# A change to a kernel

A Trainium2 kernel in raw Bass. Each change is traced through the code before it is run; then its result is given, and at the end why.

## The inputs

From the reference program:

~~~python
kernel_name = 'mk_seq_postln_d1_jaxref_r8_bf8921'
_drawn_inputs = setup_inputs
def setup_inputs(seed: int=0):
    np.random.seed(seed)
    _w = jnp.asarray
    def _L0_attn_setup():
        import jax, jax.numpy as jnp
        import numpy as np
        DIM = 128
        HEADS = 16
        DIM_HEAD = 64
        key = jax.random.key(seed)
        ks = jax.random.split(key, 6)
        inner = HEADS * DIM_HEAD
        s = lambda fan_in: 1.0 / np.sqrt(fan_in)
        return {'x': jax.random.normal(ks[0], (4, 512, DIM), dtype=jnp.float32), 'W_qkv': jax.random.normal(ks[1], (DIM, inner * 3), dtype=jnp.float32) * s(DIM), 'W_f': jax.random.normal(ks[2], (DIM_HEAD, DIM_HEAD), dtype=jnp.float32) * s(DIM_HEAD), 'b_f': jax.random.normal(ks[3], (DIM_HEAD,), dtype=jnp.float32) * 0.01, 'W_out': jax.random.normal(ks[4], (inner, DIM), dtype=jnp.float32) * s(inner), 'b_out': jax.random.normal(ks[5], (DIM,), dtype=jnp.float32) * 0.01}
    _L0_attn_in = _L0_attn_setup()
    def _L0_ffn_setup():
        import jax, jax.numpy as jnp
        import numpy as np
        NUM_EXPERTS = 8
        TOP_K = 2
        key = jax.random.key(seed)
        ks = jax.random.split(key, 6)
        B, S, D, F = (2, 256, 128, 512)
        E = NUM_EXPERTS
        sd = 1.0 / np.sqrt(D)
        sf = 1.0 / np.sqrt(F)
        return {'x': jax.random.normal(ks[0], (B, S, D), dtype=jnp.float32), 'gate_w': jax.random.normal(ks[1], (E, D), dtype=jnp.float32) * sd, 'w1': jax.random.uniform(ks[2], (F, E, D), dtype=jnp.float32, minval=-sd, maxval=sd), 'b1': jax.random.uniform(ks[3], (E, F), dtype=jnp.float32, minval=-sd, maxval=sd), 'w2': jax.random.uniform(ks[4], (D, E, F), dtype=jnp.float32, minval=-sf, maxval=sf), 'b2': jax.random.uniform(ks[5], (E, D), dtype=jnp.float32, minval=-sf, maxval=sf)}
    _L0_ffn_in = _L0_ffn_setup()
    _d = {'L0_attn_x': _L0_attn_in['x'], 'L0_attn_W_qkv': _L0_attn_in['W_qkv'], 'L0_attn_W_f': _L0_attn_in['W_f'], 'L0_attn_b_f': _L0_attn_in['b_f'], 'L0_attn_W_out': _L0_attn_in['W_out'], 'L0_attn_b_out': _L0_attn_in['b_out'], 'L0_ffn_gate_w': _L0_ffn_in['gate_w'], 'L0_ffn_w1': _L0_ffn_in['w1'], 'L0_ffn_b1': _L0_ffn_in['b1'], 'L0_ffn_w2': _L0_ffn_in['w2'], 'L0_ffn_b2': _L0_ffn_in['b2']}
    _x0 = _d['L0_attn_x']
    _d['L0_attn_x'] = jax.random.normal(jax.random.fold_in(jax.random.key(seed), 1), (8, 512, 128), dtype=_x0.dtype)
    del _x0
    return _d
def setup_inputs(seed=0):
    import zlib
    import numpy as np
    out = dict(_drawn_inputs(seed))
    spreads = {}
    factors = {'L0_attn_b_f': 8.0, 'L0_attn_b_out': 4.464, 'L0_ffn_b1': 7.025, 'L0_ffn_b2': 4.959}
    for name, (base, spread) in spreads.items():
        noise = np.random.default_rng([zlib.crc32(name.encode()), seed]).standard_normal(out[name].shape)
        drawn = base * np.exp(spread * noise) if base else spread * noise
        out[name] = jnp.asarray(drawn.astype(out[name].dtype))
    for name, factor in factors.items():
        out[name] = (out[name] * factor).astype(out[name].dtype)
    return out
~~~

## The kernel

This version passes the check below. Parts that the changes do not touch are left out, as marked.

~~~python
from contextlib import ExitStack
import numpy as np
import concourse.bass as bass
from concourse import mybir
ALU = mybir.AluOpType
ACT = mybir.ActivationFunctionType
AX_X = mybir.AxisListType.X
F32 = mybir.dt.float32
F32R = mybir.dt.float32r
BF16 = mybir.dt.bfloat16
I32 = mybir.dt.int32
U32 = mybir.dt.uint32
ds = bass.ds
P = 128
D = 128
B, S = 8, 512
N = B * S
TILES = S // P
H, DH = 16, 64
HD = H * DH
CH = HD // P
E, F = 8, 512
FC = F // P
TOPK = 2
PIECES = TILES * TOPK
BLK = 256
NBLK = (N * TOPK + E * (BLK - 1)) // BLK
REGION = N + BLK
SAFE = 6
EARLY = -(-(SAFE * S * TOPK - E * (BLK - 1)) // BLK)
LATE = NBLK - EARLY
ERAS = (4, SAFE, B - 1, B)
def whole(batches):
# ... lines 34 to 41 stand in the diff
XS_ROWS = E * REGION + BLK
NOWHERE = E * REGION
LN_EPS = 1e-5
NORM_EPS = 1e-6
RSQRT_SEED = float(0x5F3759DF)
SLOTS = 6
ROW_SLOTS = 10
KT_SLOTS = 4
W_ROW = 2 * F + FC + D
SPLIT_AT = {1: ((0, 2), (1, 5)), **{b: ((b, 3),) for b in range(2, B)}}
W_SLOTS = 8
_C = {}
_at = 0
for _name, _n in (("ident", P), ("tri", P), ("ones", P), ("mask", CH * 32), ("iota", E), ("dest", B * TILES * TOPK),
                  ("first", E), ("block", NBLK), ("step", 16), ("turn", len(ERAS) * E), ("take", 2), ("spread", HD)):
    _C[_name] = (_at, _at + _n)
    _at += _n
C_COLS = _at
QUAD = 32
def shape_constants():
    c = np.zeros((P, C_COLS), np.float32)
    def put(name, value):
        lo, hi = _C[name]
# ... lines 65 to 84 left out
def program(nc, x, xT, wqkvT, wf, bf, wout, bout, gwT, w12, consts, out):
    ctx = ExitStack()
    with ctx:
        def sb(name, shape, dt=F32):
            return ctx.enter_context(nc.sbuf_tensor(name, shape, dt))
        def pb(name, shape, dt=F32):
            return ctx.enter_context(nc.psum_tensor(name, shape, dt))
        def sem(name):
            return ctx.enter_context(nc.semaphore(name))
# ... lines 94 to 96 left out
        cst = sb("cst", [P, _C["spread"][0]])
        def con(name, rows=P):
            lo, hi = _C[name]
            return cst[0:rows, lo:hi]
# ... lines 101 to 123 left out
        bout_col = sb("bout_col", [P, 1])
        gw = sb("gw", [P, E])
        gwc = sb("gwc", [P, E])
        ones_b = sb("ones_b", [P, P], BF16)
        tri_b = sb("tri_b", [P, P], BF16)
        ksd = sb("ksd", [P, CH, QUAD])
        rn = sb("rn", [P, 2, S])
        r_hi, r_rest = sb("r_hi", [P, S], F32R), sb("r_rest", [P, S])
        spread = sb("spread", [P, CH, P], F32R)
# ... lines 133 to 145 left out
        rank = sb("rank", [P, TILES, E])
        picked = sb("picked", [P, TILES, TOPK, E])
        posf = sb("posf", [P, TILES, TOPK])
# ... lines 149 to 155 stand in the diff
        taken = sb("taken", [1, 1 + 2 * E])
        share = sb("share", [1, 2 * E])
        left = sb("left", [1, len(ERAS) * E])
        at_row = sb("at_row", [1, len(ERAS) * E])
        jump = sb("jump", [1, len(ERAS) * E])
        endi = sb("endi", [1, E], I32)
        past = [sb(f"past{i}", [1, LATE * len(ERAS) * E]) for i in range(2)]
        tab = sb("tab", [1, 3, NBLK])
        tabi = sb("tabi", [1, 2, NBLK], I32)
        wqkvT_sb = q_act[:, :, :].rearrange("p c s -> p (c s)")[:, 0:3 * HD].rearrange("p (c d) -> p c d", d=D)
# ... lines 166 to 172 left out
        hT = [q_space[:, v * FC * BLK:(v + 1) * FC * BLK].rearrange("p (c s) -> p c s", c=FC) for v in range(2)]
        yrow = [q_space[:, 2 * FC * BLK + 2 * u * D:2 * FC * BLK + 2 * (u + 1) * D].rearrange("p (c d) -> p c d", d=D) for u in range(SLOTS)]
        xrow = [space[:, 2 * u * ROW:2 * (u + 1) * ROW].rearrange("p (c d) -> p c d", d=ROW)
# ... lines 176 to 179 left out
        b2_bc = [w[:, None, 2 * F + FC:].broadcast_to([P, 2, D]) for w in w_raw]
        w2_all = x_raw[:, :, :].rearrange("p c d -> p (c d)")
        x1_space = x1[:, :, :].rearrange("p c d -> p (c d)")
        pair = [space[:, i * TILES * TOPK * D:(i + 1) * TILES * TOPK * D].rearrange("p (t k d) -> p t k d", k=TOPK, d=D)
                for space, i in ((x1_space, 0), (x1_space, 1), (x1_space, 2), (x1_space, 3), (qn_space, 0), (qn_space, 1), (vo, 0), (vo, 1))]
        psA = pb("psA", [P, 2, 1024])
        psG = pb("psG", [P, 2, 512])
# ... lines 187 to 190 left out
        psO_z = psO[:, :].rearrange("p (t d) -> p t d", d=D)
        psS_c = psS[:, TILES * E:(2 * TILES + 1) * E].rearrange("p (t e) -> p t e", e=E)
        psX2 = [psG[:, 0, 0:BLK], psO[:, 0:BLK]]
        psH = [psA[:, v, :].rearrange("p (c s) -> p c s", c=FC) for v in range(2)]
# ... lines 195 to 200 stand in the diff
            sem(n) for n in ("in_ident", "in_bf", "in_c", "in_fold", "in_x0", "in_x", "in_small"))
        cleared, zero_ready, filled = (sem(n) for n in ("cleared", "zero_ready", "filled"))
        cast, fold_pe, fold_hi, fold_lo, mean_pe, gwc_ready = (
            sem(n) for n in ("cast", "fold_pe", "fold_hi", "fold_lo", "mean_pe", "gwc_ready"))
        xT_h, xT_l, x_h, x_l = (sem(n) for n in ("xT_h", "xT_l", "x_h", "x_l"))
        kT_pe, kT_done, kr_pe, k_h, k_l, q_pe, q_done, g_pe, g_done, m_pe, m_first, m_second = (
            sem(n) for n in ("kT_pe", "kT_done", "kr_pe", "k_h", "k_l", "q_pe", "q_done", "g_pe", "g_done", "m_pe", "m_first", "m_second"))
        ksum_done, ks_done, n_pe, n_step, qn_done, o_pe, zT_done = (
            sem(n) for n in ("ksum_done", "ks_done", "n_pe", "n_step", "qn_done", "o_pe", "zT_done"))
        z_pe, l_pe, c_pe, st_step, ln_step, x1_done, route, exp_done, table = (
            sem(n) for n in ("z_pe", "l_pe", "c_pe", "st_step", "ln_step", "x1_done", "route", "exp_done", "table"))
        e_x, e_w, e_out = ([sem(f"{n}{u}") for u in range(ROW_SLOTS)] for n in ("e_x", "e_w", "e_out"))
        e_T, e_Th, e_Tl, e_up, e_gelu, e_down, e_y0, e_y1, e_y = (
            sem(n) for n in ("e_T", "e_Th", "e_Tl", "e_up", "e_gelu", "e_down", "e_y0", "e_y1", "e_y"))
        in_w1 = [sem(f"in_w1_{i}") for i in range(2)]
        w1_h, w1_l = sem("w1_h"), sem("w1_l")
        w1_out = [sem(f"w1_out{i}") for i in range(2)]
        wb_in, w2_in = sem("wb_in"), sem("w2_in")
        in_xr0, in_fold_q, in_fold_v, tab_step = (sem(n) for n in ("in_xr0", "in_fold_q", "in_fold_v", "tab_step"))
        r_h, r_l, bc_pe, in_spread, spread_ready = (sem(n) for n in ("r_h", "r_l", "bc_pe", "in_spread", "spread_ready"))
        warmed, ends, padded, filled_rows = sem("warmed"), sem("ends"), sem("padded"), sem("filled_rows")
        scattered_2 = [sem(f"scattered_{i}") for i in range(2)]
        scattered_last, cleared_row = [sem(f"scattered{o}") for o in (B - 2, B - 1)], sem("cleared_row")
# ... lines 224 to 229 stand in the diff
            def __init__(self, eng, which, done):
                self.eng, self.which, self.n = eng, which, done
            def __call__(self, ins):
                ins.then_inc(self.which, 1)
                self.n = self.n + 1
            def wait(self):
                self.eng.wait_ge(self.which, self.n)
# ... lines 237 to 241 left out
        @block.sync
        def _(sp):
            wqkv_v = wqkvT.rearrange("(c p) d -> p c d", p=P)
# ... lines 245 to 250 stand in the diff
            wout_v = wout.rearrange("(c a p) n -> a p c n", a=2, p=DH)
            for a in range(2):
                sp.dma_start(woutd[DH * a:DH * a + DH, :, a, :], wout_v[a]).then_inc(in_fold_v, 16)
            sp.dma_start(x_raw[:, 0:TILES, :], x_v[:, 0:TILES, :]).then_inc(in_xr0, 16)
            sp.dma_start(spread_raw[:, :, :], consts[:, _C["spread"][0]:C_COLS].rearrange("p (c d) -> p c d", d=P)).then_inc(in_spread, 16)
            sp.dma_start(xT_raw[:, S:N], xT[:, S:]).then_inc(in_x, 16)
            sp.dma_start(x_raw[:, TILES:, :], x_v[:, TILES:, :]).then_inc(in_x, 16)
            sp.wait_ge(zero_ready, 2)
            sp.dma_start(xs[NOWHERE:NOWHERE + BLK, :].rearrange("(p f) c -> p f c", p=P), zeros[:, :, :]).then_inc(filled, 16)
            def load_w1(ex):
                sp.dma_start(w1_raw[ex % 2], w12[ex, :, 0:F]).then_inc(in_w1[ex % 2], 16)
            sp.dma_start(wb[:, :, 2 * F:2 * F + FC], w12[:, :, F:F + FC]).then_inc(wb_in, 16)
            sp.dma_start(wb[:, :, 2 * F + FC:], w12[:, :, F + FC + FC * D:]).then_inc(wb_in, 16)
# ... lines 264 to 272 left out
            sp.dma_start(w2_all.rearrange("p (e n) -> p e n", e=E), w12[:, :, F + FC:F + FC + FC * D].rearrange("e p n -> p e n")).then_inc(w2_in, 16)
# ... lines 274 to 277 left out
            def load_weights(n):
                expert = sp.value_load(tabi[0:1, 0, n:n + 1], min_val=0, max_val=E - 1)
                if n >= W_SLOTS:
                    sp.wait_ge(e_y, n - W_SLOTS + 1)
                sp.dma_start(w_raw[n % W_SLOTS], wb[ds(expert, 1), :, :].rearrange("a p n -> (a p) n")).then_inc(e_w[n % W_SLOTS], 16)
            def load_rows(n):
                first = sp.value_load(tabi[0:1, 1, n:n + 1], min_val=0, max_val=NOWHERE)
# ... lines 285 to 333 left out
        def _(pool):
# ... lines 335 to 347 left out
            low(xT_lo[:, :], xT_raw[:, 0:S], xT_hi[:, :]).then_inc(xT_l, 1)
            for b in range(B + 1):
# ... lines 350 to 357 left out
                        pool.wait_ge(o_pe, CH * (b - 1) + 4)
                    scatter(b - 2, range(TILES, PIECES))
                if b + 1 < B:
# ... lines 361 to 369 stand in the diff
                if 4 <= n < 4 + PIECES:
                    scatter(B - 1, (n - 4,))
                store(n)
        @block.tensor
        def _(pe):
            mm = pe.matmul
            def three(outp, a_hi, a_lo, b_hi, b_lo, start=True, stop=True):
                mm(outp, a_hi, b_hi, start=start, stop=False)
                mm(outp, a_hi, b_lo, start=False, stop=False)
                return mm(outp, a_lo, b_hi, start=False, stop=stop)
            pe.wait_ge(zero_ready, 1)
            for _ in range(10):
                mm(psS[:, 0:P], zeros[:, 0, 0:P], zeros[:, 0, 0:P], start=True, stop=True)
            pe.wait_ge(in_fold, 48)
            for c in range(CH):
                last = mm(psA[:, 1, c * P:(c + 1) * P], wqkvT_sb[:, CH + c, :], wfd[:, :], start=True, stop=True)
                if c % 4 == 3:
                    last.then_inc(fold_pe, 1)
            def fold_queries():
                pe.wait_ge(in_fold_q, 16)
                for c in range(CH):
                    last = mm(psG[:, c // 4, c % 4 * P:(c % 4 + 1) * P], wqkvT_sb[:, c, :], wfd[:, :], start=True, stop=True)
                last.then_inc(fold_pe, 1)
            def gate_mean():
                pe.wait_ge(in_c, 16)
                pe.wait_ge(in_small, 32)
                mm(psS[:, 0:E], con("ones"), gw[:, :], start=True, stop=True).then_inc(mean_pe, 1)
            def fold_values():
                pe.wait_ge(in_fold_v, 48)
                pe.wait_ge(cast, 6)
                for cc in range(CH):
# ... lines 401 to 404 left out
                    last = mm((psO, psS, psG[:, 0, :], psG[:, 1, :])[cc // 2][:, cc % 2 * 256:(cc % 2 + 1) * 256],
# ... lines 406 to 408 left out
            def logits(p):
                pe.wait_ge(zT_done, p + 1)
                pe.wait_ge(route, ROUTE_STEPS * p)
                for j in range(TILES):
                    last = mm(psS_l[:, j, :], zT[:, j * P:(j + 1) * P], gwc[:, :], start=True, stop=True)
                last.then_inc(l_pe, 1)
                for j in range(TILES):
                    last = pe.transpose(psO_z[:, j, :], zT[:, j * P:(j + 1) * P], con("ident"))
                last.then_inc(z_pe, 1)
            def ranks(o):
                pe.wait_ge(route, ROUTE_STEPS * o + HOT_AT)
                mm(psS_c[:, :, :], tri_b[:, :], hot_sum[:, :, :], start=True, stop=False)
                for j in range(TILES):
                    last = mm(psS_c[:, j + 1:, :], ones_b[:, :], hot_sum[:, j:j + 1, :].broadcast_to([P, TILES - j, E]),
                              start=False, stop=j == TILES - 1)
                last.then_inc(c_pe, 1)
            def attention(b):
                cur, prev = b < B, 1 <= b <= B
# ... lines 427 to 436 left out
                def turn_keys(c):
# ... lines 438 to 448 left out
                    for t in range(TILES):
                        at = slice(t * P, (t + 1) * P)
                        last = pe.transpose(bankA[2 + c % 2][:, at], kT[:, (CH * b + c) % KT_SLOTS, at], con("ident"))
# ... lines 452 to 478 left out
                def norms():
# ... lines 480 to 485 left out
                    for c in range(CH):
                        at = slice(c % 4 * QUAD, (c % 4 + 1) * QUAD)
                        last = mm(psG[at, 1, :], ksd[:, c, :], q_act[:, c, :], start=c < 4, stop=c >= 4, tile_position=(0, c % 4 * QUAD))
                    last.then_inc(n_pe, 1)
                def gram(h, tiles):
                    if tiles[0] == 0:
                        if h == 0:
                            pe.wait_ge(x_l, b + 1)
                            pe.wait_ge(k_l, CH * (b + 1))
                            if b == 0:
                                pe.wait_ge(fold_lo, 6)
                        else:
                            pe.wait_ge(n_step, N_STEPS * b + 1)
                    cols = slice(h * 512, (h + 1) * 512)
                    for t in tiles:
                        last = three(psG[:, h, :], x_hi[:, t, :], x_lo[:, t, :], k_hi[:, t, cols], k_lo[:, t, cols],
                                     start=t == 0, stop=t == TILES - 1)
                    if tiles[-1] == TILES - 1:
                        last.then_inc(g_pe, 1)
                def mix(half):
                    pe.wait_ge(g_done, 2 * b + half + 1)
                    for i in range(H // 2):
                        h, a = half * H // 2 + i, i % 2
                        last = mm(bankA[2 + half][a * DH:(a + 1) * DH, i // 2 * D:(i // 2 + 1) * D], gm[:, h * DH:(h + 1) * DH],
                                  vo[:, h * D:(h + 1) * D], start=True, stop=True, tile_position=(0, a * DH))
                    last.then_inc(m_pe, 1)
# ... lines 512 to 516 left out
                for c in range(CH):
# ... lines 518 to 527 left out
                    if prev and c:
                        output(c - 1)
                if prev:
                    output(CH - 1)
                if cur:
                    if b == 0:
                        fold_values()
                    for c in range(CH // 2):
                        queries(c)
                    if prev:
# ... lines 538 to 549 stand in the diff
                attention(b)
            def turn_rows(n):
                pe.wait_ge(e_x[n % ROW_SLOTS], 16 * (n // ROW_SLOTS) + 16)
# ... lines 553 to 556 left out
                for c in range(2):
                    last = pe.transpose(psX2[bank_of(n)][:, c * P:(c + 1) * P], xrow[n % ROW_SLOTS][:, c, 0:D], con("ident"))
                last.then_inc(e_T, 1)
# ... lines 560 to 565 left out
            def first_layer(n):
                v = n % 2
                u = n % W_SLOTS
                pe.wait_ge(e_Tl, n + 1)
                pe.wait_ge(e_w[u], 16 * (n // W_SLOTS) + 16)
                if n >= 2:
                    pe.wait_ge(e_gelu, FC * (n - 1))
                at = slice(v * BLK, (v + 1) * BLK)
                for c in range(FC):
                    three(psH[v][:, c, :], w1_slot[u][:, c * P:(c + 1) * P], w1_slot[u][:, F + c * P:F + (c + 1) * P],
                          xT_hi[:, at], xT_lo[:, at]).then_inc(e_up, 1)
            def second_layer(n, expert):
                v = n % 2
                pe.wait_ge(e_gelu, FC * (n + 1))
                if n >= 1:
# ... lines 581 to 587 stand in the diff
                    turn_rows(n)
                if 1 <= n <= NBLK:
                    first_layer(n - 1)
                if n == 1:
                    logits(B - 1)
                if n >= 2:
                    second_layer(n - 2, expert)
                if 1 <= n <= NBLK:
                    expert = choose(n - 1)
# ... lines 597 to 599 left out
        def _(act):
            def hi(out_, in_, func=ACT.Copy, **kw):
                return act.activation(out_, in_, func, **kw)
            act.wait_ge(cleared, 1)
            for r in (0, DH):
                act.dma_start(wfd[r:r + DH, r:r + DH], wf).then_inc(in_fold, 16)
# ... lines 606 to 614 stand in the diff
            hi(xT_hi[:, :], xT_raw[:, 0:S]).then_inc(xT_h, 1)
            for i in range(2):
                act.wait_ge(fold_pe, i + 1)
                hi(wk_hi[:, i * 512:(i + 1) * 512], psA[:, 1, i * 512:(i + 1) * 512]).then_inc(fold_hi, 1)
# ... lines 619 to 622 left out
            def fill(o):
# ... lines 624 to 626 left out
                hi(rows_2[o % 2][:, :, :, 0:D], x1[:, o * TILES:(o + 1) * TILES, None, :].broadcast_to([P, TILES, TOPK, D]), scale=0.5).then_inc(filled_rows, 1)
            def first_norm(p):
                act.wait_ge(ln_step, LN_STEPS * (p + 1))
                for j in range(TILES):
                    act.activation(x1[:, p * TILES + j, :], psO_z[:, j, :], ACT.Identity,
                                   bias=ln[:, 3, j:j + 1], scale=ln[:, 1, j:j + 1]).then_inc(x1_done, 1)
            def attention(b):
                cur, prev = b < B, 1 <= b <= B
                p = b - 1
                def key(c):
# ... lines 637 to 641 left out
                    hi(kT[:, n % KT_SLOTS, :], bankA[c % 2], ACT.Relu, bias=bf_col[:, 0:1]).then_inc(kT_done, 1)
                def key_hi(c):
# ... lines 644 to 646 left out
                    hi(k_hi[:, :, c * P:(c + 1) * P], bankA[2 + c % 2].rearrange("p (t d) -> p t d", d=P)).then_inc(k_h, 1)
# ... lines 648 to 664 left out
                for c in range(CH):
# ... lines 666 to 669 left out
                    for ex, at in SPLIT_AT.get(b, ()):
                        if c == at:
# ... lines 672 to 674 left out
                            hi(w1_split[ex % 2][:, 0:F], w1_raw[ex % 2]).then_inc(w1_h, 1)
                    if b == 0 and c == 4:
                        act.wait_ge(fold_pe, 3)
                        hi(wq_hi[:, :], psG[:, :, :].rearrange("p a s -> p (a s)")).then_inc(fold_hi, 1)
# ... lines 679 to 683 left out
                if cur:
                    if prev:
                        first_norm(p)
                    if b + 1 < B:
# ... lines 688 to 690 left out
                        hi(xT_hi[:, :], xT_raw[:, (b + 1) * S:(b + 2) * S]).then_inc(xT_h, 1)
                    if prev:
                        exponents(p)
                    for h in range(2):
                        act.wait_ge(g_pe, 2 * b + h + 1)
                        if h == 0:
                            act.wait_ge(m_pe, 2 * b)
# ... lines 698 to 707 stand in the diff
            for b in range(B + 1):
# ... lines 709 to 715 stand in the diff
                    act.activation(pair[g][:, t, 1, :], pair[g][:, t, 0, :], ACT.Identity,
                                   bias=ln[:, 3, i:i + 1], scale=ln[:, 1, i:i + 1]).then_inc(f_norm, 1)
                act.wait_ge(f_norm, TILES * g + some)
                act.dma_start(out_v[:, g * TILES:g * TILES + some, :], pair[g][:, 0:some, 1, :]).then_inc(f_out[g], 16)
            def gelu(n):
                v, u = n % 2, n % W_SLOTS
                act.wait_ge(e_w[u], 16 * (n // W_SLOTS) + 16)
                for c in range(FC):
                    act.wait_ge(e_up, FC * n + c // 2 * 2 + 2)
                    if c == 0 and n >= 2:
                        act.wait_ge(e_down, n - 1)
                    act.activation(hT[v][:, c, :], psH[v][:, c, :], ACT.Gelu_apprx_tanh,
                                   bias=w_raw[u][:, 2 * F + c:2 * F + c + 1]).then_inc(e_gelu, 1)
            for n in range(NBLK + 1):
                if n < NBLK:
                    act.wait_ge(e_T, n + 1)
                    if n >= 2:
                        act.wait_ge(e_up, FC * (n - 1))
                    v = n % 2
                    hi(xT_hi[:, v * BLK:(v + 1) * BLK], psX2[bank_of(n)], scale=2.0).then_inc(e_Th, 1)
# ... lines 736 to 747 left out
        def _(dve):
            def lo(out_, full_, hi_):
                return dve.tensor_tensor(out_, full_, hi_.bitcast(F32), ALU.subtract)
            def norm_steps(step, cols):
                v, y, t, nb = (ln[:, i, cols] for i in range(4))
                step(dve.tensor_scalar(v, mv[:, cols, 1], LN_EPS, None, ALU.add))
                step.wait()
                step(dve.tensor_scalar(y.bitcast(I32), v.bitcast(I32), -0.5, RSQRT_SEED, ALU.mult, ALU.add))
                for _ in range(3):
                    step.wait()
                    step(dve.tensor_tensor(t, y, y, ALU.mult))
                    step.wait()
                    step(dve.scalar_tensor_tensor(t, t, -0.5, v, ALU.mult, ALU.mult))
                    step.wait()
                    step(dve.scalar_tensor_tensor(y, t, 1.5, y, ALU.add, ALU.mult))
                step.wait()
                step(dve.scalar_tensor_tensor(nb, mv[:, cols, 0], -1.0, y, ALU.mult, ALU.mult))
            dve.memset(zeros[:, :, :], 0.0).then_inc(zero_ready, 1)
            dve.wait_ge(zero_ready, 1)
            dve.memset(zeros[:, :, D:D + 1].bitcast(I32), 65535).then_inc(zero_ready, 1)
            for rows_ in rows_2:
                dve.memset(rows_[:, :, :, :], 0.0).then_inc(cast, 1)
            dve.memset(hot_sum[:, :, :], 0.0).then_inc(cast, 1)
            for t_ in (*run, *run_e, taken, jump):
                dve.memset(t_[:, :], 0.0).then_inc(cleared_row, 1)
            dve.wait_ge(cleared_row, 6)
            for i in range(2):
# ... lines 775 to 795 stand in the diff
                    old, new = pair[i % 2], pair[(i + 1) % 2]
                    tb(dve.tensor_tensor(new[:, 16:16 + n], old[:, 16:16 + n], old[:, 16 - by:16 - by + n], ALU.add))
                    tb.wait()
                return pair[len(shifts) % 2]
            def place_blocks(cum, n):
                eras = n // E
                tb(dve.scalar_tensor_tensor(at_row[:, 0:n].rearrange("p (a e) -> p a e", e=E), at_row[:, 0:n].rearrange("p (a e) -> p a e", e=E),
                                            float(BLK), first_[:, None, :].broadcast_to([1, eras, E]), ALU.mult, ALU.add))
                tb.wait()
                tb(dve.tensor_tensor(jump[:, 0:n - 1], at_row[:, 1:n], at_row[:, 0:n - 1], ALU.subtract))
                if eras > 2:
                    tb(dve.tensor_scalar(jump[:, n - 1:n], at_row[:, n - 1:n], -1.0, float(NOWHERE), ALU.mult, ALU.add))
            def gone(cum, n, k):
# ... lines 809 to 811 left out
                tb.wait()
            def summed(to, by, n, k):
                table_, scaled = (past[i][:, 0:n * k].rearrange("p (n k) -> p n k", k=k) for i in range(2))
                tb(dve.tensor_tensor(scaled, table_, by[:, None, 0:k].broadcast_to([1, n, k]), ALU.mult))
                tb.wait()
                tb(dve.tensor_reduce(tab[:, to, 0:n], scaled, AX_X, ALU.add))
                tb.wait()
            def write_table(lo_, n):
                tb(dve.scalar_tensor_tensor(tab[:, 2, 0:n], con("block", 1)[:, 0:n], float(BLK), tab[:, 1, 0:n], ALU.mult, ALU.add))
                tb.wait()
                dve.tensor_copy(tabi[:, 0, lo_:lo_ + n], tab[:, 0, 0:n]).then_inc(table, 1)
                dve.tensor_scalar(tabi[:, 1, lo_:lo_ + n], tab[:, 2, 0:n], at_row[:, 0:1], float(NOWHERE), ALU.add, ALU.min).then_inc(table, 1)
            def early_table(part):
                A, cum = run_e[0], run_e[0]
                if part == 0:
                    tb.wait()
                    tb(dve.tensor_scalar(hist[:, 0, :], hist[:, 2, :], -float(BLK - 1), None, ALU.add))
                    count(0, 3)
                    tb(dve.tensor_tensor(A[:, 16:16 + E], upto[:, 0, :], upto[:, 1, :], ALU.min))
                    tb.wait()
                    tb(dve.tensor_tensor(A[:, 16 + E:16 + 2 * E], upto[:, 0, :], A[:, 16:16 + E], ALU.subtract))
                if part == 1:
                    tb.wait()
                    running(run_e, 2 * E, (1, 2, 4, 8))
                if part == 2:
                    tb(dve.tensor_scalar(at_row[:, 0:E], cum[:, 15:15 + E], -1.0, None, ALU.mult))
                    tb(dve.tensor_tensor(at_row[:, E:2 * E], upto[:, 1, :], cum[:, 15 + E:15 + 2 * E], ALU.subtract))
                    gone(cum, EARLY, 2 * E)
                    place_blocks(cum, 2 * E)
                if part == 3:
                    summed(0, con("turn", 1), EARLY, 2 * E)
                if part == 4:
                    summed(1, jump, EARLY, 2 * E)
                    write_table(0, EARLY)
# ... lines 846 to 873 left out
            class Router:
# ... lines 875 to 885 left out
                def mark(self):
                    step = self.step
                    step.wait()
                    step(dve.tensor_copy(topf[:, :, :], topi[:, :, 0:TOPK]))
                    step.wait()
                    step(dve.tensor_tensor(hot[:, :, :, :].rearrange("p t k e -> p (t k) e"),
                                           con("iota")[:, None, :].broadcast_to([P, TILES * TOPK, E]),
                                           topf[:, :, :].rearrange("p t k -> p (t k)")[:, :, None].broadcast_to([P, TILES * TOPK, E]),
                                           ALU.is_equal))
                    step.wait()
                    step(dve.tensor_tensor(hot_sum[:, 0:TILES, :], hot[:, :, 0, :], hot[:, :, 1, :], ALU.add))
                def weigh(self):
                    step, o = self.step, self.o
                    dve.wait_ge(exp_done, o + 1)
                    step(dve.tensor_reduce(den[:, 0, :], tope[:, :, :], AX_X, ALU.add))
                    step.wait()
                    step(dve.reciprocal(den[:, 1, :], den[:, 0, :]))
                    step.wait()
                    if o >= 2:
                        dve.wait_ge(scattered_2[o % 2], 16 * TILES * TOPK * (o // 2))
                    step(dve.tensor_tensor(rows_2[o % 2][:, :, :, D + 1], tope[:, :, 0:TOPK],
                                           den[:, 1, :][:, :, None].broadcast_to([P, TILES, TOPK]), ALU.mult))
                    step(dve.tensor_copy(rows_2[o % 2][:, :, :, D].bitcast(I32),
                                         con("dest")[:, o * TILES * TOPK:(o + 1) * TILES * TOPK].rearrange("p (t k) -> p t k", k=TOPK)))
                def place(self):
                    step, o = self.step, self.o
                    dve.wait_ge(c_pe, o + 1)
                    step(dve.tensor_tensor(rank[:, :, :], psS_c[:, 0:TILES, :], base[:, None, :].broadcast_to([P, TILES, E]), ALU.add))
                    step.wait()
                    step(dve.tensor_tensor(base[:, :], base[:, :], psS_c[:, TILES, :], ALU.add))
                    step(dve.tensor_tensor(picked[:, :, :, :], hot[:, :, :, :],
                                           rank[:, :, None, :].broadcast_to([P, TILES, TOPK, E]), ALU.mult))
                    step.wait()
                    step(dve.tensor_reduce(posf[:, :, :], picked[:, :, :, :], AX_X, ALU.add))
                    step.wait()
                    step(dve.tensor_copy(pos_2[o % 2][:, :, :], posf[:, :, :]))
                    if o + 1 in ERAS:
                        remember(1 + ERAS.index(o + 1))
            def means(p):
                dve.wait_ge(z_pe, p + 1)
                st = Steps(dve, st_step, ST_STEPS * p)
# ... lines 927 to 931 left out
                st.wait()
            def scale_logits(p):
                norm_steps(Steps(dve, ln_step, LN_STEPS * p), slice(0, TILES))
                dve.wait_ge(ln_step, LN_STEPS * (p + 1))
                dve.wait_ge(l_pe, p + 1)
                dve.tensor_tensor(logit[:, :, :], psS_l, ln[:, 1, 0:TILES][:, :, None].broadcast_to([P, TILES, E]),
                                  ALU.mult).then_inc(route, 1)
# ... lines 939 to 945 stand in the diff
                        dve.wait_ge(o_pe, CH * p + c - 3)
                    dve.tensor_tensor(qn[:, c % 4, :], q_act[:, c, :], psG[:, c % 2, :], ALU.mult).then_inc(qn_done, 1)
                def key_lo(c):
                    dve.wait_ge(k_h, CH * b + c + 1)
                    at = slice(c * P, (c + 1) * P)
                    lo(k_lo[:, :, at], bankA[2 + c % 2].rearrange("p (t d) -> p t d", d=P), k_hi[:, :, at]).then_inc(k_l, 1)
                def column_sums(i):
                    n = CH * b + 2 * i
                    dve.wait_ge(kT_done, n + 2)
# ... lines 955 to 977 stand in the diff
                        dve.scalar_tensor_tensor(gwc[:, :], psS[:, 0:E], -1.0 / D, gw[:, :], ALU.mult, ALU.add).then_inc(gwc_ready, 1)
                        dve.wait_ge(fold_hi, 3)
                        lo(wq_lo[:, :], psG[:, :, :].rearrange("p a s -> p (a s)"), wq_hi[:, :]).then_inc(fold_lo, 1)
                if cur:
                    key_lo(CH - 1)
                if b == 0:
# ... lines 984 to 987 left out
                    dve.tensor_copy(spread[:, :, :], spread_raw[:, :, :]).then_inc(spread_ready, 1)
                if prev:
                    dve.wait_ge(o_pe, CH * b)
                    dve.scalar_tensor_tensor(zT[:, :], psO[:, :], bout_col[:, 0:1], xT_raw[:, p * S:(p + 1) * S],
                                             ALU.add, ALU.add).then_inc(zT_done, 1)
                if cur:
                    dve.wait_ge(ksum_done, CH // 2 * (b + 1))
# ... lines 995 to 1020 stand in the diff
                u, r = n % SLOTS, n % ROW_SLOTS
                dve.wait_ge(e_down, n + 1)
                if n >= SLOTS:
                    dve.wait_ge(e_out[(n - SLOTS) % ROW_SLOTS], 32 * ((n - SLOTS) // ROW_SLOTS + 1))
                dve.tensor_tensor(yrow[u][:, :, :], psY2[bank_of(n)], b2_bc[n % W_SLOTS], ALU.add).then_inc(e_y0, 1)
                dve.wait_ge(e_y0, n + 1)
# ... lines 1027 to 1032 stand in the diff
                dve.tensor_tensor(pair[g][:, at, 0, :], pair[g][:, at, 0, :], pair[g][:, at, 1, :], ALU.add).then_inc(f_sum, 1)
                dve.wait_ge(f_sum, g + 1 + (tiles[0] > 0))
                st = Steps(dve, f_stats, 2 * (g * TILES + tiles[0]))
                for t in tiles:
                    st(dve.bn_stats(stats[:, g * TILES + t, :], pair[g][:, t, 0, :]))
                wait_alone(dve, st.which, st.n)
                for t in tiles:
# ... lines 1040 to 1054 stand in the diff
                if n == 2:
                    last_router.pick()
                if n == 3:
                    last_router.mark()
                if n == 4:
                    last_router.weigh()
                if n == 5:
                    last_router.place()
                    last_router.step.wait()
# ... lines 1064 to 1078 stand in the diff
                                  ALU.mult, ALU.add).then_inc(f_norm_dve, 1)
def kernel(L0_attn_x, L0_attn_W_qkv, L0_attn_W_f, L0_attn_b_f, L0_attn_W_out, L0_attn_b_out,
           L0_ffn_gate_w, L0_ffn_w1, L0_ffn_b1, L0_ffn_w2, L0_ffn_b2):
# ... lines 1082 to 1085 left out
    x = np.asarray(L0_attn_x).reshape(N, D)
    w1 = np.transpose(np.asarray(L0_ffn_w1), (1, 2, 0))
    b1 = np.transpose(np.asarray(L0_ffn_b1).reshape(E, FC, P), (0, 2, 1))
    w2 = np.transpose(np.asarray(L0_ffn_w2).reshape(D, E, FC, P), (1, 3, 2, 0)).reshape(E, P, FC * D)
    b2 = np.broadcast_to(np.asarray(L0_ffn_b2)[:, None, :], (E, P, D))
# ... lines 1091 to 1102 left out
~~~

## The check

Each version is built for the chip and then run in the instruction-level simulator with its race detector on. The run must end, and the outputs must be finite and agree with the reference within bounds. A version can fail by a data race, a semaphore race, a deadlock, NaN or inf, wrong values, a read of memory that it has not written, or a refusal by the build. The simulator fills memory that was never written with NaN and refuses most reads of bytes that still belong to an earlier tile.

## Change 1, to the kernel above

~~~diff
--- before.py
+++ after.py
@@ -34,8 +34,8 @@
     return (batches * S * TOPK + E * (BLK - 1)) // BLK
 NEEDS = [max(EARLY + E, whole(4)) if g < 4 else whole(6) if g < 6 else whole(g + 1) for g in range(B)]
 FETCH = {30: 0, 31: 1, 33: 2, 34: 3, 37: 4, 38: 5}
-STAT_AT = {30: 0, 32: 1, 34: 2, 36: 3, 38: 4, 39: 5, 40: 6}
-CHAIN_AT = {37: ((0, 4),), 40: ((4, 6), (6, 7))}
+STAT_AT = {30: (0,), 32: (1,), 34: (2,), 36: (3,), 38: (4,), 40: (5, 6)}
+CHAIN_AT = {37: (0, 4), 40: (4, 7)}
 NORM_AT = {38: 0}
 PAIRED = 8
 ROW = D + 4
@@ -149,7 +149,7 @@
         pos_2 = [sb(f"pos{i}", [P, TILES, TOPK], I32) for i in range(2)]
         base = sb("base", [P, E])
         hist = sb("hist", [1, 5, E])
-        full = sb("full", [1, 3 * E, 16])
+        whole_i = sb("whole_i", [1, 5, E], I32)
         upto = sb("upto", [1, 5, E])
         run = [sb(f"run{i}", [1, 16 + len(ERAS) * E]) for i in range(2)]
         run_e = [sb(f"run_e{i}", [1, 16 + 2 * E]) for i in range(2)]
@@ -195,6 +195,8 @@
         psY2 = [bank[:, 0:2 * D].rearrange("p (t d) -> p t d", d=D) for bank in (psG[:, 1, :], psS)]
         def bank_of(n):
             return n % 2 if n >= PAIRED else 0
+        def result_at(n, t):
+            return psX2[bank_of(n)][:, 0:D] if n == NBLK - 1 and t else psY2[bank_of(n)][:, t, :]
         def before(n):
             return n if n <= PAIRED else n - 1
         in_ident, in_bf, in_c, in_fold, in_x0, in_x, in_small = (
@@ -224,6 +226,7 @@
         f_in, f_out = ([sem(f"{n}{g}") for g in range(B)] for n in ("f_in", "f_out"))
         f_sum, f_stats, f_ln, f_norm, f_norm_dve = (sem(n) for n in ("f_sum", "f_stats", "f_ln", "f_norm", "f_norm_dve"))
         f_last = [sem(f"f_last{h}") for h in range(2)]
+        e_half = sem("e_half")
         N_STEPS, LN_STEPS, ST_STEPS, ROUTE_STEPS = 3, 12, 2 * TILES, 22
         TOP_AT, HOT_AT = 10, 13
         class Steps:
@@ -245,6 +248,9 @@
             sp.dma_start(wqkvT_sb[:, CH:2 * CH, :], wqkv_v[:, CH:2 * CH, :]).then_inc(in_fold, 16)
             sp.dma_start(xT_raw[:, 0:S], xT[:, 0:S]).then_inc(in_x0, 16)
             sp.dma_start(wqkvT_sb[:, 0:CH, :], wqkv_v[:, 0:CH, :]).then_inc(in_fold_q, 16)
+            sp.dma_start(cst[:, P:], consts[:, P:_C["spread"][0]]).then_inc(in_c, 16)
+            sp.dma_start(gw[:, :], gwT).then_inc(in_small, 16)
+            sp.dma_start(bout_col[:, :], bout.rearrange("(d a) -> d a", a=1)).then_inc(in_small, 16)
             x_v = x.rearrange("(t p) d -> p t d", p=P)
             sp.dma_start(wqkvT_sb[:, 2 * CH:, :], wqkv_v[:, 2 * CH:, :]).then_inc(in_fold_v, 16)
             sp.wait_ge(cleared, 2)
@@ -361,9 +367,9 @@
                     pool.wait_ge(xT_h, b + 2)
                     low(xT_lo[:, :], xT_raw[:, (b + 1) * S:(b + 2) * S], xT_hi[:, :]).then_inc(xT_l, 1)
             def store(n):
-                pool.wait_ge(e_y, n + 1)
                 u, r = n % SLOTS, n % ROW_SLOTS
                 for c in range(2):
+                    pool.wait_ge((e_y1, e_y)[c], n + 1)
                     pool.indirect_dma_start(ys, bass.IndirectOffsetOnAxis(ap=xrow[r][:, c, D:D + 1].bitcast(I32), axis=0),
                                             yrow[u][:, c, :], None, bounds_check=TOPK * N - 1, oob_is_err=False).then_inc(e_out[r], 16)
             for n in range(NBLK):
@@ -538,12 +544,14 @@
                         logits(p)
                     for c in range(CH // 2, CH):
                         queries(c)
-                    gram(0, (0, 1))
+                    ahead = (0, 1) if b < B - 1 else (0,)
+                    gram(0, ahead)
                     norms()
-                    gram(0, (2, 3))
+                    gram(0, range(len(ahead), TILES))
+                    gram(1, (0, 1))
                     if prev:
                         ranks(p)
-                    gram(1, (0, 1, 2, 3))
+                    gram(1, (2, 3))
                     mix(0)
                     mix(1)
             for b in range(B + 1):
@@ -581,7 +589,9 @@
                     pe.wait_ge(e_y0, before(n))
                 for t in range(2):
                     for c in range(FC):
-                        last = mm(psY2[bank_of(n)][:, t, :], hT[v][:, c, t * P:(t + 1) * P], w2_all[:, ds(expert * (FC * D) + c * D, D)], start=c == 0, stop=c == FC - 1)
+                        last = mm(result_at(n, t), hT[v][:, c, t * P:(t + 1) * P], w2_all[:, ds(expert * (FC * D) + c * D, D)], start=c == 0, stop=c == FC - 1)
+                    if n == NBLK - 1 and t == 0:
+                        last.then_inc(e_half, 1)
                 last.then_inc(e_down, 1)
             for n in range(NBLK + 2):
                 if n < NBLK:
@@ -606,9 +616,6 @@
             for r in (0, DH):
                 act.dma_start(bf_col[r:r + DH, :], bf.rearrange("(d a) -> d a", a=1)).then_inc(in_bf, 16)
             act.dma_start(cst[:, 0:P], consts[:, 0:P]).then_inc(in_ident, 16)
-            act.dma_start(cst[:, P:], consts[:, P:_C["spread"][0]]).then_inc(in_c, 16)
-            act.dma_start(gw[:, :], gwT).then_inc(in_small, 16)
-            act.dma_start(bout_col[:, :], bout.rearrange("(d a) -> d a", a=1)).then_inc(in_small, 16)
             act.wait_ge(zero_ready, 1)
             act.activation(warm[:, 0:1], zeros[:, 0, 0:1], ACT.Copy).then_inc(warmed, 1)
             act.wait_ge(in_x0, 16)
@@ -698,10 +705,12 @@
                         hi(gm[:, h * 512:(h + 1) * 512], psG[:, h, :]).then_inc(g_done, 1)
                         if h == 0 and prev:
                             fill(p)
-                    act.wait_ge(n_step, N_STEPS * (b + 1))
                     act.wait_ge(r_l, b)
-                    hi(r_hi[:, :], rn[:, 1, :]).then_inc(r_h, 1)
-                    hi(r_rest[:, :], rn[:, 1, :], scale=con("take")[:, 1:2]).then_inc(r_h, 1)
+                    for h in range(2):
+                        half = slice(h * S // 2, (h + 1) * S // 2)
+                        act.wait_ge(n_step, N_STEPS * b + 2 + h)
+                        hi(r_hi[:, half], rn[:, 1, half]).then_inc(r_h, 1)
+                        hi(r_rest[:, half], rn[:, 1, half], scale=con("take")[:, 1:2]).then_inc(r_h, 1)
                     act.wait_ge(m_pe, 2 * b + 1)
                     act.wait_ge(o_pe, CH * b)
                     hi(mixed[:, 0:CH // 2, :], bankA[2].rearrange("p (c d) -> p c d", d=D)).then_inc(m_first, 1)
@@ -709,7 +718,7 @@
                 attention(b)
             act.activation(warm[:, 1:2], zeros[:, 0, 0:1], ACT.Gelu_apprx_tanh).then_inc(warmed, 1)
             def last_norm(g):
-                act.wait_ge(f_ln, LN_STEPS * (1 if g < 4 else 2 if g < 6 else g - 3))
+                act.wait_ge(f_ln, LN_STEPS * (1 if g < 4 else 2 if g < B - 1 else 3))
                 some = TILES if g < B - 1 else 2
                 for t in range(some):
                     i = g * TILES + t
@@ -775,21 +784,18 @@
                 dve.wait_ge(fold_hi, i + 1)
                 at_ = slice(i * 512, (i + 1) * 512)
                 lo(wk_lo[:, at_], psA[:, 1, at_], wk_hi[:, at_]).then_inc(fold_lo, 1)
-            dve.wait_ge(in_c, 16)
-            dve.wait_ge(in_ident, 16)
-            dve.tensor_copy(ones_b[:, :], con("ones")).then_inc(cast, 1)
-            dve.tensor_copy(tri_b[:, :], con("tri")).then_inc(cast, 1)
-            dve.tensor_copy(base[:, :], con("first")).then_inc(cast, 1)
             first_ = con("first", 1)
             tb = Steps(dve, tab_step, 0)
             def remember(i):
                 tb(dve.tensor_tensor(hist[:, i, :], base[0:1, :], first_, ALU.subtract))
             def count(lo_, n):
                 tb.wait()
-                tb(dve.tensor_tensor(full[:, 0:n * E, :], hist[:, lo_:lo_ + n, :].rearrange("p r e -> p (r e)")[:, :, None].broadcast_to([1, n * E, 16]),
-                                     con("step", 1)[:, None, :].broadcast_to([1, n * E, 16]), ALU.is_gt))
+                rows_ = slice(lo_, lo_ + n)
+                tb(dve.tensor_scalar(whole_i[:, rows_, :], hist[:, rows_, :], float(BLK - 1), None, ALU.add))
                 tb.wait()
-                tb(dve.tensor_reduce(upto[:, lo_:lo_ + n, :].rearrange("p r e -> p (r e)"), full[:, 0:n * E, :], AX_X, ALU.add))
+                tb(dve.tensor_scalar(whole_i[:, rows_, :], whole_i[:, rows_, :], 8, None, ALU.logical_shift_right))
+                tb.wait()
+                tb(dve.tensor_copy(upto[:, rows_, :], whole_i[:, rows_, :]))
                 tb.wait()
             def running(pair, n, shifts):
                 for i, by in enumerate(shifts):
@@ -939,7 +945,7 @@
             def attention(b):
                 cur, prev = b < B, 1 <= b <= B
                 p = b - 1
-                router = Router(p)
+                router = routers[p] if cur and prev else None
                 def normalise(c):
                     dve.wait_ge(bc_pe, CH * p + c + 1)
                     if c >= 4:
@@ -955,23 +961,35 @@
                     if i == 0:
                         dve.wait_ge(ks_done, b)
                     dve.tensor_reduce(ksum[:, 2 * i:2 * i + 2], kT[:, n % KT_SLOTS:n % KT_SLOTS + 2, :], AX_X, ALU.add).then_inc(ksum_done, 1)
-                def mixed_second():
+                def mixed_second(b):
                     dve.wait_ge(m_pe, 2 * b + 2)
                     dve.wait_ge(o_pe, CH * b)
                     dve.tensor_copy(mixed[:, CH // 2:, :], bankA[3].rearrange("p (c d) -> p c d", d=D)).then_inc(m_second, 1)
                 for c in range(CH):
                     if prev:
                         normalise(c)
+                    if b == B and c == 2:
+                        mixed_second(B - 1)
+                    if b == B and c == 3:
+                        routers[B - 2].weigh()
+                    if b == B and c == 5:
+                        routers[B - 2].place()
                     if cur and c:
                         key_lo(c - 1)
                     if cur and c % 2:
                         column_sums(c // 2)
-                    if b == B - 1 and 1 <= c <= 5:
-                        early_table(c - 1)
+                    if b == B - 1 and c % 2 == 0:
+                        early_table(c // 2)
                     for ex, at in SPLIT_AT.get(b, ()):
                         if c == at + 1:
                             dve.wait_ge(w1_h, ex + 1)
                             lo(w1_split[ex % 2][:, F:], w1_raw[ex % 2], w1_split[ex % 2][:, 0:F]).then_inc(w1_l, 1)
+                    if b == 0 and c == 4:
+                        dve.wait_ge(in_c, 16)
+                        dve.wait_ge(in_ident, 16)
+                        dve.tensor_copy(ones_b[:, :], con("ones")).then_inc(cast, 1)
+                        dve.tensor_copy(tri_b[:, :], con("tri")).then_inc(cast, 1)
+                        dve.tensor_copy(base[:, :], con("first")).then_inc(cast, 1)
                     if b == 0 and c == 6:
                         dve.wait_ge(mean_pe, 1)
                         dve.wait_ge(in_small, 32)
@@ -995,26 +1013,31 @@
                     dve.wait_ge(n_pe, b)
                     dve.tensor_tensor(ksd[:, :, :], con("mask").rearrange("p (c h) -> p c h", h=QUAD),
                                       ksum[:, :, None].broadcast_to([P, CH, QUAD]), ALU.mult).then_inc(ks_done, 1)
+                if b == B - 1:
+                    early_table(4)
                 if cur and prev:
                     means(p)
                     scale_logits(p)
                     router.pick()
-                    router.mark()
                 if cur:
                     dve.wait_ge(n_pe, b + 1)
                     ns = Steps(dve, n_step, N_STEPS * b)
                     ns(dve.tensor_scalar(rn[:, 0, :], psG[:, 1, :], NORM_EPS, None, ALU.add))
+                    if prev:
+                        router.mark()
                     ns.wait()
                     for h in range(2):
                         half = slice(h * S // 2, (h + 1) * S // 2)
                         ns(dve.reciprocal(rn[:, 1, half], rn[:, 0, half]))
-                    if prev:
+                    if 1 <= b < B - 1:
                         router.weigh()
                         router.place()
-                    dve.wait_ge(r_h, 2 * b + 2)
+                    dve.wait_ge(r_h, 4 * (b + 1))
                     dve.scalar_tensor_tensor(r_hl[:, :], r_hi[:, :].bitcast(F32), con("take")[:, 0:1], r_rest[:, :],
                                              ALU.mult, ALU.add).then_inc(r_l, 1)
-                    mixed_second()
+                    if b < B - 1:
+                        mixed_second(b)
+            routers = [Router(o) for o in range(B)]
             for b in range(B + 1):
                 attention(b)
             def result(n):
@@ -1027,6 +1050,15 @@
                 for c in range(2):
                     dve.scalar_tensor_tensor(yrow[u][:, c, :], yrow[u][:, c, :], xrow[r][:, c, D + 1:D + 2], xrow[r][:, c, 0:D],
                                              ALU.mult, ALU.add).then_inc((e_y1, e_y)[c], 1)
+            def last_result(c):
+                n = NBLK - 1
+                u, r = n % SLOTS, n % ROW_SLOTS
+                dve.wait_ge((e_half, e_down)[c], (1, n + 1)[c])
+                dve.wait_ge(e_out[(n - SLOTS) % ROW_SLOTS], 32 * ((n - SLOTS) // ROW_SLOTS + 1))
+                dve.tensor_tensor(yrow[u][:, c, :], result_at(n, c), b2_bc[n % W_SLOTS][:, c, :], ALU.add).then_inc(e_y0, 1)
+                dve.wait_ge(e_y0, n + 1 + c)
+                dve.scalar_tensor_tensor(yrow[u][:, c, :], yrow[u][:, c, :], xrow[r][:, c, D + 1:D + 2], xrow[r][:, c, 0:D],
+                                         ALU.mult, ALU.add).then_inc((e_y1, e_y)[c], 1)
             def last_means(g, tiles, arrived):
                 dve.wait_ge(arrived, 16)
                 at = slice(tiles[0], tiles[-1] + 1)
@@ -1040,15 +1072,18 @@
                     st(dve.bn_aggr(mv[:, g * TILES + t, :], stats[:, g * TILES + t, :]))
                 st.wait()
             def last_chain(lo_, hi_):
-                norm_steps(Steps(dve, f_ln, LN_STEPS * (0 if lo_ < 4 else 1 if lo_ < 6 else lo_ - 4)), slice(lo_ * TILES, hi_ * TILES))
-            last_router = Router(B - 1)
+                norm_steps(Steps(dve, f_ln, LN_STEPS * (0 if lo_ < 4 else 1 if lo_ < B - 1 else 2)), slice(lo_ * TILES, hi_ * TILES))
+            last_router = routers[B - 1]
             for n in range(NBLK + 2):
                 if n < NBLK:
                     at = slice(n % 2 * BLK, (n % 2 + 1) * BLK)
                     dve.wait_ge(e_Th, n + 1)
                     dve.scalar_tensor_tensor(xT_lo[:, at], psX2[bank_of(n)], 2.0, xT_hi[:, at].bitcast(F32), ALU.mult, ALU.subtract).then_inc(e_Tl, 1)
-                if n >= 2:
+                if 2 <= n <= NBLK:
                     result(n - 2)
+                if n == NBLK + 1:
+                    for c in range(2):
+                        last_result(c)
                 if n == 1:
                     means(B - 1)
                     scale_logits(B - 1)
@@ -1064,15 +1099,14 @@
                     dve.tensor_copy(endi[:, :], base[0:1, :]).then_inc(ends, 1)
                 if 6 <= n < 11:
                     late_table(n - 6)
-                if n in STAT_AT:
-                    last_means(STAT_AT[n], range(TILES), f_in[STAT_AT[n]])
+                for g in STAT_AT.get(n, ()):
+                    last_means(g, range(TILES), f_in[g])
                 if n in CHAIN_AT:
-                    for groups in CHAIN_AT[n]:
-                        last_chain(*groups)
+                    last_chain(*CHAIN_AT[n])
             for h in range(2):
                 last_means(B - 1, range(2 * h, 2 * h + 2), f_last[h])
             last_chain(B - 1, B)
-            dve.wait_ge(f_ln, LN_STEPS * 4)
+            dve.wait_ge(f_ln, LN_STEPS * 3)
             for t in range(2, TILES):
                 i = (B - 1) * TILES + t
                 dve.tensor_scalar(pair[B - 1][:, t, 1, :], pair[B - 1][:, t, 0, :], ln[:, 1, i:i + 1], ln[:, 3, i:i + 1],
~~~

### Trace

1. The hunks, in order.
- `STAT_AT`, `CHAIN_AT`: tuples of groups; chains become (0,4), (4,7), and later (7,8).
- `full` goes, `whole_i` [1,5,E] I32 arrives; `count` uses add, shift and copy.
- `result_at`, `e_half`, `last_result`: block NBLK-1 is split over two PSUM banks.
- SP takes the DMAs of `cst[:, P:]`, `gw` and `bout_col` from ACT; the DVE casts move to b=0, c=4.
- `store` waits on `e_y1` or `e_y` per half.
- PE interleaves `gram(1, (0, 1))` before `ranks`; `ahead` is (0,) at b=7.
- ACT splits `r_hi`/`r_rest` in halves, so `r_h` grows by 4 per batch.
- DVE: `routers` list; `mark` after the first `ns`; at b=7 `weigh`, `place` and `mixed_second` are deferred to b=8; `early_table` goes to c=0,2,4,6 and a tail.
- `f_ln` counts become 12, 24, 36.

2. `count`. Are the values the same? The old form counted steps below hist, a count of started blocks if `step` holds multiples of 256 (its values are left out). The new one is (hist+255)>>8. Hist 0 gives 0, 1 gives 1, 256 gives 1, 4096 gives 4351>>8 = 16. Row 0 holds hist[2]-255, so it becomes hist[2]>>8, never negative. All integers are far below 2^24, so the fp32 add is exact. The shift has I32 input and output and an integer 8; the Trainium skill states that bit-vector mode keeps raw bits and takes the immediate as a raw pattern, so the integer literal fits. `tb.wait()` stands after each of the three operations. The in-place shift is elementwise. Closed, apart from the builder's encoding of 8, which is not printed.

3. The moved DMAs. Who reads `cst[:, P:]` before arrival? PE `gate_mean` waits `in_c` 16 and `in_small` 32 itself. DVE waits `in_c` at b=0, c=4, before `con("mask")` and before `gwc` at c=6. ACT reads `con("take")` only after `n_step` 2, which follows the DVE wait. The destinations are separate buffers. `cast` still totals 2+1+3 = 6; PE waits for 6 in `fold_values`, after its c loop. DVE at c=4 waits there only for DMAs issued early on SP and ACT, so no circle arises. `ones_b` and `tri_b` are read in `ranks`, behind `route`, and `base` in `place`, all later on DVE. PE's ident wait in `turn_keys` is left out; the old DVE ident wait came after the `fold_lo` increments for wk, so those never supplied that order.

4. PE reorder at b=3. `gram(0,(0,1))`, `norms` (psG bank 1, `n_pe`), `gram(0, range(2,4))`, then `gram(1,(0,1))` waits `n_step` 10. DVE issues that step, `ns(... psG[:, 1, :] ...)`, before `mark`, so bank 1 is free when written. Does `ranks` block? It waits for HOT_AT, which `mark` reaches after the first `ns` without needing PE again. Then `gram(1,(2,3))` ends the group with start only at t=0. Bank 0 and bank 1 groups are separate zero regions. At b=7, `range(1,4)` works with `tiles[0]` and `tiles[-1]`. `place` waits `c_pe`, and PE reaches that without needing `place`. No deadlock here.

5. ACT halves, b=0: `n_step` goes 1 (add), 2 (half 0), 3 (half 1). ACT waits 2 then 3, reading exactly those columns. `r_h` ends at 4, the DVE wait is `4 * (b + 1)` = 4; at b=7 it is 32. ACT's `r_l` wait protects `r_hi` and `r_rest` from overwrite.

6. Deferred work at b=8. `mixed_second(B - 1)` waits `m_pe` 16 and `o_pe` 56; both are reached by PE before it leaves attention(7) and output of batch 6. Could PE wait for `m_second` too early? Normalise(2) needs `bc_pe`, issued before output(1). The waits in `output` are left out; the two halves cover CH 0 to 3 and 4 to 7, so a wait for the second half belongs to c=4, by when DVE is past c=2. This cannot be closed from printed lines.

`weigh` for o=6 waits `exp_done` 7 (ACT, attention(7)) and `scattered_2[0]` at 384, the pieces of batches 0, 2, 4. `place` waits `c_pe` 7, already given. `hot` belongs to batch 6 until `last_router.mark()` at n=3, and `tope` until after `last_router.pick()` at n=2, both afterwards on DVE. PE's `logits(7)` waits `route` 154, all 22 steps of seven routers, so psS is not overwritten while `place` reads it. At b=8 PE writes psG and psO. `Router(p)` was built for -1 and twice for 7 before, so its constructor can hardly emit anything.

7. `early_table` at b=7: parts 0 to 3 at c=0,2,4,6, part 4 after `ks_done`. `remember(2)` ran in place(5) at b=6, and part 0 starts with `tb.wait()`. `remember(3)` is now at b=8, still after all early parts. The running order of `tb` is unchanged.

8. Last block. NBLK = (8192+2040)//256 = 39, so n=38, bank 0. t=0 goes to psG[:,1,0:128], t=1 to psG[:,0,0:128]. Is the second one still read as `psX2[0]`? Its last use is turn_rows(38); `first_layer(38)` waits `e_Tl` 39, after both ACT and DVE reads, and precedes `second_layer(38)` on PE. DVE reading bank 1 while PE writes bank 0 is no collision. PE's wait is `e_y0` ≥ 37, result(36), which frees bank 0.

`e_half` becomes 1 on the last t=0 matmul. DVE: result(37) leaves `e_y0` at 38; c=0 makes 39 and waits 39; c=1 makes 40 and waits 40. `e_down` 39 comes with t=1. The slot wait is `e_out[2]` at 32·4 = 128, the form `result` uses. b2 and `xrow` bytes reach DVE through PE's `e_w` and `e_x` waits before `e_half`. The slices `[:, c, :]` are [P,D] on both sides, with one PSUM input.

9. `store`: c=0 needs `e_y1` n+1, incremented by the very operation that writes yrow half 0; c=1 needs `e_y`. For n=38 both come from `last_result`. Each half is complete when sent.

10. Tail. At n=38 group 4, at n=40 groups 5 and 6, in order, so `f_stats` bases and `f_sum` g+1 agree. FETCH of group 5 at 38 precedes. `last_chain(4,7)` starts at 12 and ends at 24; `last_chain(7,8)` ends at 36, matching `LN_STEPS * 3`. ACT waits 12, 24, 36 by group.

11. Weighing: no fault is met. The riskiest new access is PE's write of t=1 into psG bank 0, closed by `pe.wait_ge(e_Tl, n + 1)`. The residue is the hidden `m_second` wait and the shift immediate, neither shown wrong. The forecast is a pass.

Verdict before the run: it passes the check (chance of passing: 83 in 100).

### Result

The version passed the check. It also gave the right result on a Trainium2 chip.

## Why change 1 passed

A near version failed with a data race:

~~~text
PsumBankConflict: PSUM bank conflict (core 0): DVE READ(psG) and the earlier PE WRITE(psG) both use PSUM bank 5, partitions 0-31, and nothing orders them: the earlier instruction is PE instruction #2149 and engine DVE is only synchronized with PE instructions through #2145.
Prior Instruction I-6264 :  PE Matmult out=[dt.float32@psG_set+640:[[1024, 128], [1, 128]]] in=[dt.float32@x_raw_set:R[PE_tmp_6258][[4096, 128], [1, 128]], dt.float32@q_act_set+896:[[4096, 128], [1, 128]]] start_tensor_calc=False stop_tensor_calc=True tile_size=(128, 128) tile_position=(0, 0)  update:S[e_down]++1
[cut]
~~~

From that version to this one:

~~~diff
--- before.py
+++ after.py
@@ -196,4 +196,6 @@
         def bank_of(n):
             return n % 2 if n >= PAIRED else 0
+        def result_at(n, t):
+            return psX2[bank_of(n)][:, 0:D] if n == NBLK - 1 and t else psY2[bank_of(n)][:, t, :]
         def before(n):
             return n if n <= PAIRED else n - 1
@@ -588,5 +590,5 @@
                 for t in range(2):
                     for c in range(FC):
-                        last = mm(psY2[bank_of(n)][:, t, :], hT[v][:, c, t * P:(t + 1) * P], w2_all[:, ds(expert * (FC * D) + c * D, D)], start=c == 0, stop=c == FC - 1)
+                        last = mm(result_at(n, t), hT[v][:, c, t * P:(t + 1) * P], w2_all[:, ds(expert * (FC * D) + c * D, D)], start=c == 0, stop=c == FC - 1)
                     if n == NBLK - 1 and t == 0:
                         last.then_inc(e_half, 1)
@@ -1054,5 +1056,5 @@
                 dve.wait_ge((e_half, e_down)[c], (1, n + 1)[c])
                 dve.wait_ge(e_out[(n - SLOTS) % ROW_SLOTS], 32 * ((n - SLOTS) // ROW_SLOTS + 1))
-                dve.tensor_tensor(yrow[u][:, c, :], psY2[bank_of(n)][:, c, :], b2_bc[n % W_SLOTS][:, c, :], ALU.add).then_inc(e_y0, 1)
+                dve.tensor_tensor(yrow[u][:, c, :], result_at(n, c), b2_bc[n % W_SLOTS][:, c, :], ALU.add).then_inc(e_y0, 1)
                 dve.wait_ge(e_y0, n + 1 + c)
                 dve.scalar_tensor_tensor(yrow[u][:, c, :], yrow[u][:, c, :], xrow[r][:, c, D + 1:D + 2], xrow[r][:, c, 0:D],
~~~

The change lets DVE start on the last block while PE still computes its other half. For n = 38, `e_half` fires after the t=0 matmuls and `last_result(0)` reads that half. Meanwhile PE writes t=1, ordered only by the later `e_down`.

That is safe because `result_at` returns `psX2[bank_of(n)][:, 0:D]` for `n == NBLK - 1 and t`. Since `bank_of(38)` is 0, t=0 lies in `psG[:, 1, 0:128]` and t=1 in `psG[:, 0, 0:128]`, two different banks. The bytes reused in `psG[:, 0, :]` are free: `first_layer(38)` waits `e_Tl` 39 earlier on PE, after the ACT and DVE reads of `psX2[0]`.

The near version kept both halves in `psY2[0]`. Its message names a matmul into `psG_set+640`, which is 512 + 128, the t=1 columns of `psG[:, 1, :]`, with update `e_down`. DVE was synchronized through #2145, and #2149 is four later, matching FC = 4 matmuls for t=1. The DVE read is likely the `ALU.add` of `last_result(0)`, after `e_half`.

The deciding rule, in the message and the PSUM skill page, is that two engines must not touch one bank and quadrant at once, even at disjoint columns. The near version on a chip: not run.

The trace in hindsight. The forecast was right. Step 8 decided it: it placed t=0 in `psG[:,1,0:128]` and t=1 in `psG[:,0,0:128]`, said that reading one bank while PE writes the other is no collision, and closed the reuse with `e_Tl` 39. The recounted values 39 blocks, `e_out[2]` at 128, `e_y0` at 37, 38, 39 and 40, `scattered_2[0]` at 384 and `r_h` at 32 all hold. 

Step 6 rested on left-out lines for the waits in `output`, step 2 on left-out values of `step` and an assumed encoding of the immediate 8. The pass settles for this run that `mixed_second(B - 1)` at c == 2 does not deadlock and that the build takes the shift; the chip gave the right result too.

To carry over. When a change signals half of a matmul result early so that another engine can read it, check that the half still being written lies in a different PSUM bank, and that the earlier readers of that borrowed bank are waited for; disjoint columns of one bank and quadrant are not enough.
